# A change to a kernel

A Trainium2 kernel in raw Bass. Each change is traced through the code before it is run; then its result is given, and at the end why.

## The inputs

From the reference program:

~~~python
kernel_name = 'mk_hybrid_d1_jaxref_r8_8c681b'
~~~

The reference program's inputs, by name, type and shape:

~~~text
L0_attn_a_x: float32 [16, 256, 128]
L0_attn_a_gamma: float32 [1, 1, 128]
L0_attn_a_beta: float32 [1, 1, 128]
L0_attn_a_w_qkv: float32 [128, 384]
L0_attn_a_w_out: float32 [128, 128]
L0_attn_a_b_out: float32 [128]
L0_attn_b_w_qkv: float32 [384, 128]
L0_attn_b_b_qkv: float32 [384]
L0_attn_b_w_o: float32 [128, 128]
L0_attn_b_b_o: float32 [128]
L0_attn_b_w_iq: float32 [256, 128]
L0_attn_b_b_iq: float32 [256]
L0_attn_b_w_ik: float32 [64, 128]
L0_attn_b_b_ik: float32 [64]
L0_attn_b_w_iw: float32 [4, 128]
L0_attn_b_b_iw: float32 [4]
L0_ffn_Wr: float32 [128, 8]
L0_ffn_br: float32 [8]
L0_ffn_W1: float32 [8, 128, 512]
L0_ffn_b1: float32 [8, 512]
L0_ffn_W2: float32 [8, 512, 128]
L0_ffn_b2: float32 [8, 128]
~~~

## The kernel

This version passes the check below. Parts that the changes do not touch are left out, as marked.

~~~python
from contextlib import ExitStack
import numpy as np
import concourse.bass as bass
from concourse import mybir
F32 = mybir.dt.float32
BF16 = mybir.dt.bfloat16
I32 = mybir.dt.int32
U32 = mybir.dt.uint32
ALU = mybir.AluOpType
ACT = mybir.ActivationFunctionType
AX = mybir.AxisListType
P = 128
B, S, D = 16, 256, 128
C = S // P
T = B * C
TOKENS = B * S
HEADS, DIM_HEAD = 4, 32
IDX_HEADS, IDX_DIM, TOP_K = 4, 64, 32
E, F = 8, 512
FC = F // P
NT = T + E - 1
TURN = 6
TE_LEN = 8 * -(-NT // TURN)
EPS = 1e-5
ROW = 2 * D + E
NEG = -3.0e38
MAGIC = 1.5 * 2.0**23
W1_AT, W2_AT, B1_AT, B2_AT = 0, F, 2 * F, 2 * F + FC
W_LEN = 2 * F + FC + D
CONSTS = [("ident", P), ("blocks", P), ("tri", P), ("ones", P), ("cos", S), ("sin", S), ("slot1", P),
          ("tile", NT), ("turns", TE_LEN), ("down", E), ("keep", E * T), ("starts", T), ("col", T), ("part1", 1)]
CONST_AT, CONST_LEN = {}, 0
# ... lines 33 to 36 left out
    half = D // 2
# ... lines 38 to 59 left out
    def __init__(self, base, unroll=1, turn=0):
        self.base, self.unroll, self.turn = base, unroll, turn
    def item(self, lag):
        return self.base - lag + self.unroll * self.turn
    def slot(self, lag, ring):
        return (self.base - lag) % ring
    def lap(self, lag, ring):
        return (self.base - lag) // ring + self.unroll // ring * self.turn
    def on(self, lag, items):
        return not isinstance(self.turn, int) or 0 <= self.base - lag < items
def steps(eng, items, lag, head, unroll, ahead=0):
    turns = (items - ahead - head) // unroll
    for s in range(head):
        yield Step(s)
    with eng.Fori(0, turns) as turn:
        for k in range(unroll):
            yield Step(head + k, unroll, turn)
    for s in range(head + turns * unroll, items + lag):
        yield Step(s)
def after(eng, sem, count):
    if not isinstance(count, int) or count > 0:
        eng.wait_ge(sem, count)
def alone(eng, sem, count, passed):
    if not isinstance(count, int) or count > 0:
        eng.wait_ge(sem, count)
        eng.sem_inc(passed, 1)
def build(nc, x, w_attn, w_idx, w_experts, b1_cols, b2, w_router, cols, b_out, b_o, b_iw, b_r, consts, out):
    with ExitStack() as ctx:
        def sb(name, shape, dt=F32):
            return ctx.enter_context(nc.sbuf_tensor(name, shape, dt))
        def sem(name):
            return ctx.enter_context(nc.semaphore(name))
        def sems(name, n):
            return [sem(f"{name}{i}") for i in range(n)]
        bank = [ctx.enter_context(nc.psum_tensor(f"bank{i}", [P, 512], F32)) for i in range(8)]
        rows_dram = [nc.dram_tensor(f"rows{i}", [TOKENS, ROW], F32, kind="Internal").ap() for i in range(2)]
        x2_dram = nc.dram_tensor("x2", [NT * P, D], F32, kind="Internal").ap()
        X = sb("X", [P, T, D])
        cst = sb("cst", [P, CONST_LEN])
        WE = sb("WE", [P, E, W_LEN])
        WA = sb("WA", [P, 4 * D])
        WR = sb("WR", [P, E])
        COL = sb("COL", [P, 10])
        WB = sb("WB", [P, 10 * D])
        WVO = sb("WVO", [P, D])
# ... lines 105 to 107 left out
        rowc = sb("rowc", [1, C * (IDX_HEADS + E)])
# ... lines 109 to 111 left out
        xfT = [sb(f"xfT{i}", [P, S]) for i in range(2)]
# ... lines 113 to 117 left out
        def const(name):
            a, b = CONST_AT[name]
            return cst[:, a:b]
        ident, ones = const("ident"), const("ones")
# ... lines 122 to 157 left out
        G_RING, Y_RING = 6, 6
# ... lines 159 to 174 left out
        xb = [sb(f"xb{i}", [P, C, D]) for i in range(2)]
        xbT = [sb(f"xbT{i}", [P, S]) for i in range(2)]
        qk = [sb(f"qk{i}", [P, 4, S]) for i in range(2)]
        qr = [sb(f"qr{i}", [P, 2, S]) for i in range(2)]
        iq = [sb(f"iq{i}", [P, 2, S]) for i in range(2)]
        ik = [sb(f"ik{i}", [P, S]) for i in range(2)]
        vb = [sb(f"vb{i}", [P, C, D]) for i in range(2)]
        iw = [sb(f"iw{i}", [P, C, IDX_HEADS]) for i in range(2)]
        rel = [sb(f"rel{i}", [P, C, IDX_HEADS, S]) for i in range(2)]
        part = [sb(f"part{i}", [P, C, 2, S]) for i in range(2)]
        half_sum = [sb(f"half_sum{i}", [P, C, S]) for i in range(2)]
# ... lines 186 to 188 left out
        lg = [sb(f"lg{i}", [P, C, S]) for i in range(2)]
        lmax = sb("lmax", [P, C])
        lnb = [sb(f"lnb{i}", [P, C]) for i in range(2)]
        pr = lg
        psm = [sb(f"psm{i}", [P, C]) for i in range(2)]
        pinv = sb("pinv", [P, C])
        prT = [sb(f"prT{i}", [P, C, S]) for i in range(2)]
# ... lines 196 to 206 left out
        tails = []
# ... lines 208 to 215 left out
        b_ = {k: sem(f"b_{k}") for k in
              ("init", "bo", "wvo", "bvr", "st", "mv", "ve", "rs", "xb", "T", "xbT", "pj", "pje", "rp", "qr", "iwe",
               "idx", "rel", "prt", "hs", "s1", "wk", "v", "S", "ttr", "lnb", "exp", "PT", "prT", "PV", "pinv",
               "xbias", "fin", "pc")} | {"x": sems("b_x", 2)}
        def xrows(dram, b, lo, hi):
            return dram[bass.ds(b * S, S), lo:hi].rearrange("(c p) d -> p c d", p=P)
        def tiles(b):
            return bass.ds(b * C, C)
        def experts_of(engine, st):
            at = (st.base // TURN + st.turn) * 8
            _, values = nc.values_load_multi_w_load_instructions(
                te[0:1, bass.ds(at, TURN)], engines=(engine,), min_val=0, max_val=E - 1,
                skip_runtime_bounds_check_because="they were clamped to the last expert when they were written")
            return values
# ... lines 230 to 250 left out
            def store_rows(n, st, lag, x_of):
                t, dram = tails[n], rows_dram[n]
                b, r = st.item(lag), st.slot(lag, 2)
                sp.wait_ge(t["xf"], b + 1)
                sp.dma_start(xrows(dram, b, 0, D), xf[r][:, :, :]).then_inc(t["store"][r], 16)
                sp.wait_ge(t["x"], b + 1)
                sp.dma_start(xrows(dram, b, D, 2 * D), x_of(b, r)).then_inc(t["store"][r], 16)
                sp.wait_ge(t["lg"], b + 1)
                sp.dma_start(xrows(dram, b, 2 * D, ROW), logits[:, tiles(b), :]).then_inc(t["rest"], 16)
# ... lines 260 to 270 left out
        def _(pool):
# ... lines 272 to 279 left out
            def rstd(t, vpe, mv, rs, b, r):
                pool.wait_ge(t["mv"], b + 1)
                after(pool, t["rs"], b)
                pool.tensor_tensor(vpe[:, :], mv[r][:, :, 1], eps[:, :], ALU.add).then_inc(t["ve"], 1)
                pool.wait_ge(t["ve"], b + 1)
                after(pool, t["xf"] if "xf" in t else t["xb"], b - 1)
                pool.tensor_tensor(rs[r][:, :], vpe[:, :], mhalf[:, 0, 0:C], ALU.pow).then_inc(t["rs"], 1)
            pool.wait_ge(ld_w, 128)
            for st in steps(pool, B, 3, 7, 4, ahead=1):
                if st.on(1, B):
                    b, r = st.item(1), st.slot(1, 2)
                    pool.wait_ge(a_pt, b + 1)
                    pool.tensor_tensor(xres[r][:, :, :], xres[r][:, :, :],
                                       bout_bc[:, :].unsqueeze(1).to_broadcast([P, C, D]), ALU.add).then_inc(a_xres, 1)
                if st.on(3, B):
                    rstd(tails[0], vpe3, mv3, rs3, st.item(3), st.slot(3, 2))
            def experts_pool(n):
                f = ffns[n]
                for i in range(2):
                    pool.wait_ge(tails[n]["store"][i], 32 * (B // 2))
                pool.wait_ge(tails[n]["rest"], 16 * B)
                pool.wait_ge(rt["idx"], 3 * n + 2)
                for j in range(NT + G_RING):
                    if j < NT:
                        after(pool, f["y"], j + 1 - G_RING)
                        pool.indirect_dma_start(xg[j % G_RING][:, :], None, rows_dram[n],
                                                bass.IndirectOffsetOnAxis(ap=gidx[:, j:j + 1], axis=0)
                                                ).then_inc(f["g"][j % G_RING], 16)
                    k = j - G_RING
                    if n == 1 and k >= 0:
                        pool.wait_ge(f["y"], k + 1)
                        pool.indirect_dma_start(out, bass.IndirectOffsetOnAxis(ap=sidx[:, k:k + 1], axis=0),
                                                yo[k % Y_RING][:, :], None, bounds_check=TOKENS - 1,
                                                oob_is_err=False).then_inc(f["s"][k % Y_RING], 16)
            experts_pool(0)
            def gather_x(st, lag):
                b, r = st.item(lag), st.slot(lag, 2)
                after(pool, b_["xb"], b - 1)
                after(pool, b_["xbias"], b - 1)
                for c in range(C):
                    after(pool, b_["x"][r], 16 * C * st.lap(lag, 2))
                    pool.tensor_copy(pcur[r][:, c:c + 1], pidx[:, bass.ds(b * C + c, 1)]).then_inc(b_["pc"], 1)
                for c in range(C):
                    alone(pool, b_["pc"], C * b + c + 1, passed["pool"])
                    pool.indirect_dma_start(xin[r][:, c, :], None, x2_dram,
                                            bass.IndirectOffsetOnAxis(ap=pcur[r][:, c:c + 1], axis=0)
                                            ).then_inc(b_["x"][r], 16)
            for i in range(Y_RING):
                pool.wait_ge(ffns[0]["s"][i], 16 * len(range(i, NT, Y_RING)))
            pool.wait_ge(rt["idx"], 3)
            gather_x(Step(0), 0)
            pool.wait_ge(b_["bo"], 1)
            rstd(b_, vpe2, mv2, rs2, 0, 0)
            for st in steps(pool, B, 2, 6, 2, ahead=1):
                b, r = st.item(0), st.slot(0, 2)
                if st.on(-1, B):
                    gather_x(st, -1)
                    rstd(b_, vpe2, mv2, rs2, st.item(-1), st.slot(-1, 2))
                if st.on(0, B):
                    pool.wait_ge(b_["pje"], 8 * b + 7)
                    pool.tensor_tensor(qk[r][:, 0:2, :], qk[r][:, 0:2, :], const("cos").unsqueeze(1).to_broadcast([P, 2, S]),
                                       ALU.mult).then_inc(b_["rp"], 1)
                    pool.tensor_tensor(qk[r][:, 2:4, :], qk[r][:, 2:4, :], const("sin").unsqueeze(1).to_broadcast([P, 2, S]),
                                       ALU.mult).then_inc(b_["rp"], 1)
                    pool.wait_ge(b_["rp"], 2 * (b + 1))
                    after(pool, b_["S"], C * (b - 1))
                    pool.tensor_tensor(qr[r][:, :, :], qk[r][:, 0:2, :], qk[r][:, 2:4, :], ALU.add).then_inc(b_["qr"], 1)
                    after(pool, tails[1]["x"], b - 1)
                    pool.wait_ge(b_["x"][r], 16 * C * (st.lap(0, 2) + 1))
                    pool.tensor_tensor(xbias[r][:, :, :], xin[r], bo_bc[:, :].unsqueeze(1).to_broadcast([P, C, D]),
                                       ALU.add).then_inc(b_["xbias"], 1)
                if st.on(0, B):
                    for c in range(C):
                        pool.wait_ge(b_["prt"], C * b + c + 1)
                        after(pool, b_["s1"], C * (b - 1))
                        pool.tensor_tensor(half_sum[r][:, c, :], part[r][:, c, 0, :], part[r][:, c, 1, :],
                                           ALU.add).then_inc(b_["hs"], 1)
                if st.on(2, B):
                    rstd(tails[1], vpe3, mv3, rs3, st.item(2), st.slot(2, 2))
            experts_pool(1)
        @block.tensor
        def _(pe):
            def router(n, b, r, where):
                t = tails[n]
                pe.wait_ge(t["xfT"], b + 1)
                after(pe, t["lg"], b)
                pe.matmul(where, ones[0:1, :], rowc[:, C * IDX_HEADS:], start=True, stop=False)
                for c in range(C):
                    mm = pe.matmul(where[:, c * E:(c + 1) * E], xfT[r][:, c * P:(c + 1) * P], WR[:, :],
                                   start=False, stop=(c == C - 1))
                mm.then_inc(t["R"], 1)
            def turn_xf(n, b, r, where):
                t = tails[n]
                pe.wait_ge(t["xf"], b + 1)
                after(pe, t["xfT"], b)
                after(pe, t["lg"], b)
                for c in range(C):
                    mm = pe.transpose(where[:, c * P:(c + 1) * P], xf[r][:, c, :], ident)
                mm.then_inc(t["T"], 1)
            pe.wait_ge(ld_c, 16)
            pe.wait_ge(ld_w, 128)
            for st in steps(pe, B, 6, 7, 4, ahead=1):
# ... lines 382 to 395 left out
                if st.on(2, B):
                    p, q = st.item(2), st.slot(2, 2)
                    pe.wait_ge(a_cm, p + 1)
                    pe.matmul(bank[3][:, D:2 * D], cm[q][:, :], WA[:, 3 * D:4 * D], start=True, stop=True).then_inc(a_G, 1)
                if st.on(6, B):
                    router(0, st.item(6), st.slot(6, 2), bank[6][:, S:S + C * E])
# ... lines 402 to 434 left out
            def route_tensor(n):
                pe.wait_ge(rt["rtot"], n + 1)
                pe.matmul(bank[0][:, 0:E], const("tri"), rtot[:, :], start=True, stop=True)
                pe.matmul(bank[0][:, E:2 * E], ones, rtot[:, :], start=True, stop=True).then_inc(rt["tot"], 1)
                for c in range(T):
                    if c % 8 == 0:
                        pe.wait_ge(rt["slots"], 5 * n + c // 8 + 2)
                    mm = pe.matmul(bank[1][:, 0:2 * NT], oneh_slot[:, c, :],
                                   oneh_tile[:, c, :, :].rearrange("p a b -> p (a b)"), start=(c == 0), stop=(c == T - 1))
                mm.then_inc(rt["inv"], 1)
            def experts_tensor(n):
                f = ffns[n]
                pe.wait_ge(rt["idx"], 3 * n + 2)
                for st in steps(pe, NT, 2, 2 * TURN, TURN):
                    if st.on(0, NT):
                        j, r, g = st.item(0), st.slot(0, 2), st.slot(0, G_RING)
                        pe.wait_ge(f["g"][g], 16 * (st.lap(0, G_RING) + 1))
                        after(pe, f["xgT"], j - 1)
                        pe.transpose(bank[6 + r][:, 0:P], xg[g][:, 0:D], ident).then_inc(f["T"], 1)
                    if st.on(1, NT):
                        j, r = st.item(1), st.slot(1, 2)
                        pe.wait_ge(f["xgT"], j + 1)
                        pe.wait_ge(f["w1"], j + 1)
                        after(pe, f["hA"], 2 * (j - 1))
                        after(pe, f["hV"], 2 * (j - 1))
                        for k in range(FC):
                            mm = pe.matmul(bank[r + 2 * (k // 2)][:, k % 2 * P:(k % 2 + 1) * P],
                                           w1[r][:, k * P:(k + 1) * P], xgT[r][:, :], start=True, stop=True)
                            if k % 2:
                                mm.then_inc(f["H"], 1)
                    if st.on(2, NT):
                        j, r = st.item(2), st.slot(2, 2)
                        pe.wait_ge(f["hA"], 2 * (j + 1))
                        pe.wait_ge(f["hV"], 2 * (j + 1))
                        pe.wait_ge(f["w2"], j + 1)
                        after(pe, f["y"], j - 1)
                        for k in range(FC):
                            mm = pe.matmul(bank[4 + r][:, 0:D], hT[r][:, k, :], w2[r][:, k * D:(k + 1) * D],
                                           start=(k == 0), stop=(k == FC - 1))
                        mm.then_inc(f["Y"], 1)
# ... lines 475 to 479 left out
            pe.matmul(bank[2][:, 0:D], WB[:, 8 * D:9 * D], WB[:, 7 * D:8 * D], start=True, stop=True)
            pe.matmul(bank[3][:, 0:D], bv_rep[:, :], WB[:, 7 * D:8 * D], start=True, stop=True).then_inc(b_["wvo"], 1)
            pe.wait_ge(b_["init"], 1)
            pe.wait_ge(b_["bo"], 1)
            half = [bank[2][:, 0:S], bank[3][:, 0:S]]
            for st in steps(pe, B, 3, 6, 2, ahead=1):
                if st.on(0, B):
                    b, r = st.item(0), st.slot(0, 2)
                    pe.wait_ge(b_["xb"], b + 1)
                    after(pe, b_["iwe"], b)
                    after(pe, tails[1]["lg"], b - 3)
                    for c in range(C):
                        mm = pe.transpose(bank[5][:, c * P:(c + 1) * P], xb[r][:, c, :], ident)
                    mm.then_inc(b_["T"], 1)
                if st.on(1, B):
                    b, r = st.item(1), st.slot(1, 2)
                    pe.wait_ge(b_["qr"], b + 1)
                    after(pe, b_["ttr"], C * b)
                    for c in range(C):
                        pe.matmul(bank[6][:, c * S:(c + 1) * S], qr[r][:, 0, c * P:(c + 1) * P], qr[r][:, 1, :],
                                  start=True, stop=True).then_inc(b_["S"], 1)
                def project(lo, hi):
                    b, r = st.item(0), st.slot(0, 2)
                    for i in range(lo, hi):
                        after(pe, b_["pje"], 8 * b + i - 1)
                        pe.matmul(half[i % 2], WB[:, i * D:(i + 1) * D], xbT[r][:, :], start=True, stop=True).then_inc(b_["pj"], 1)
                if st.on(0, B):
                    pe.wait_ge(b_["xbT"], st.item(0) + 1)
                    project(0, 4)
                if st.on(2, B):
                    b, r = st.item(2), st.slot(2, 2)
                    after(pe, b_["prT"], b)
                    for c in range(C):
                        pe.wait_ge(b_["exp"], C * b + c + 1)
                        for k in range(C):
                            mm = pe.transpose(bank[4][:, c * S + k * P:c * S + (k + 1) * P], pr[r][:, c, k * P:(k + 1) * P], ident)
                    mm.then_inc(b_["PT"], 1)
                if st.on(0, B):
                    b, r = st.item(0), st.slot(0, 2)
                    project(4, 7)
                    pe.matmul(bank[5][:, S:S + C * IDX_HEADS], ones[0:1, :], rowc[:, 0:C * IDX_HEADS], start=True, stop=False)
                    for c in range(C):
                        mm = pe.matmul(bank[5][:, S + c * IDX_HEADS:S + (c + 1) * IDX_HEADS], xbT[r][:, c * P:(c + 1) * P],
                                       WB[:, 9 * D:9 * D + IDX_HEADS], start=False, stop=(c == C - 1))
                    mm.then_inc(b_["pj"], 1)
                def index_scores(c):
                    b, r = st.item(0), st.slot(0, 2)
                    for h in range(IDX_HEADS):
                        lo = IDX_DIM * (h % 2)
                        if h < 2:
                            after(pe, b_["rel"], 2 * (C * b + c - 1) + h + 1)
                        mm = pe.matmul(bank[h % 2][:, h // 2 * S:(h // 2 + 1) * S],
                                       iq[r][lo:lo + IDX_DIM, h // 2, c * P:(c + 1) * P], ik[r][lo:lo + IDX_DIM, :],
                                       start=True, stop=True)
                        if h >= 2:
                            mm.then_inc(b_["idx"], 1)
                if st.on(0, B):
                    index_scores(0)
                if st.on(2, B):
                    b, r = st.item(2), st.slot(2, 2)
                    pe.wait_ge(b_["prT"], b + 1)
                    after(pe, tails[1]["x"], b)
                    for c in range(C):
                        for k in range(C):
                            mm = pe.matmul(bank[7][:, c * D:(c + 1) * D], prT[r][:, c, k * P:(k + 1) * P], vb[r][:, k, :],
                                           start=(k == 0), stop=(k == C - 1))
                        mm.then_inc(b_["PV"], 1)
                if st.on(0, B):
                    b, r = st.item(0), st.slot(0, 2)
                    pe.wait_ge(b_["pje"], 8 * b + 6)
                    for c in range(C):
                        mm = pe.matmul(half[1][:, c * D:(c + 1) * D], xbT[r][:, c * P:(c + 1) * P], WVO[:, :],
                                       start=True, stop=True)
                    mm.then_inc(b_["pj"], 1)
                if st.on(3, B):
                    pe.wait_ge(b_["iwe"], st.item(0) + 1 if st.on(0, B) else B)
                    turn_xf(1, st.item(3), st.slot(3, 2), bank[5][:, 0:S])
                if st.on(0, B):
                    index_scores(1)
                if st.on(3, B):
                    router(1, st.item(3), st.slot(3, 2), bank[5][:, S + C * IDX_HEADS:S + C * IDX_HEADS + C * E])
            route_tensor(1)
            experts_tensor(1)
        @block.scalar
        def _(act):
            def xf_out(n, b, r, where):
                t = tails[n]
                act.wait_ge(t["T"], b + 1)
                after(act, t["R"], b - 1)
                act.activation(xfT[r][:, :], where, ACT.Copy).then_inc(t["xfT"], 1)
            def logits_out(n, b, where):
                t = tails[n]
                act.wait_ge(t["R"], b + 1)
                act.activation(logits[:, tiles(b), :], where.rearrange("p (c e) -> p c e", c=C), ACT.Copy).then_inc(t["lg"], 1)
            act.preload_act_table(ACT.Exp)
            act.wait_ge(ld_w, 128)
            act.wait_ge(a_coef, 4)
            for st in steps(act, B, 6, 7, 4, ahead=1):
                b, r = st.item(0), st.slot(0, 2)
                if st.on(0, B):
# ... lines 580 to 582 left out
                    act.activation(xaT[k][:, :], bank[2][:, 0:S], ACT.Identity, scale=COL[:, 0:1],
                                   bias=COL[:, 1:2]).then_inc(a_xaT, 1)
                if st.on(1, B):
                    p, q = st.item(1), st.slot(1, 2)
                    act.wait_ge(a_ekT, p + 1)
                    after(act, a_ctx, p - 1)
                    act.activation(ek[q][:, :, :], bank[5][:, 0:S].rearrange("p (c d) -> p c d", c=C), ACT.Copy).then_inc(a_ek, 1)
                if st.on(6, B):
                    logits_out(0, st.item(6), bank[6][:, S:S + C * E])
                if st.on(2, B):
                    p, q = st.item(2), st.slot(2, 2)
                    act.wait_ge(a_H, p + 1)
                    after(act, a_out, p - 1)
                    act.activation(Hs[q][:, :], bank[7][:, 0:D], ACT.Copy).then_inc(a_Hs, 1)
                if st.on(0, B):
                    act.wait_ge(a_kneg, b + 1)
# ... lines 599 to 616 left out
            def route_scalar(n):
                act.wait_ge(rt["sub"], n + 1)
                act.activation(r_b[:, :, :], r_a[:, :, :], ACT.Exp).then_inc(rt["exp"], 1)
            def experts_scalar(n):
                f = ffns[n]
                if n == 0:
                    act.wait_ge(ld_we, 48)
                act.wait_ge(rt["te"], n + 1)
                act.preload_act_table(ACT.Exp)
                for st in steps(act, NT, 2, 2 * TURN, TURN):
                    if st.base % TURN == 0 and st.on(0, NT):
                        experts = experts_of(mybir.EngineType.Activation, st)
                    if st.on(0, NT):
                        j, r = st.item(0), st.slot(0, 2)
                        after(act, f["H"], 2 * (j - 1))
                        act.activation(w1[r][:, :], WE[:, bass.ds(experts[st.base % TURN], 1), W1_AT:W1_AT + F
                                                       ].rearrange("p a w -> p (a w)"), ACT.Copy).then_inc(f["w1"], 1)
                        act.wait_ge(f["T"], j + 1)
                        act.activation(xgT[r][:, :], bank[6 + r][:, 0:P], ACT.Copy).then_inc(f["xgT"], 1)
                    if st.on(1, NT):
                        j, r = st.item(1), st.slot(1, 2)
                        act.wait_ge(f["w2"], j + 1)
                        act.wait_ge(f["H"], 2 * j + 1)
                        for k in range(FC // 2):
                            act.activation(hT[r][:, k, :], bank[r][:, k * P:(k + 1) * P], ACT.Relu,
                                           bias=w2[r][:, F + k:F + k + 1]).then_inc(f["hA"], 1)
                    if st.on(0, NT):
                        j, r, g = st.item(0), st.slot(0, 2), st.slot(0, G_RING)
                        act.wait_ge(f["neg"], j + 1)
                        after(act, f["y"], j + 1 - Y_RING)
                        act.activation(lexp[r][:, :], xg[g][:, 2 * D:ROW], ACT.Exp, bias=lneg[r][:, :],
                                       accum_out=lsum[st.slot(0, Y_RING)][:, :]).then_inc(f["exp"], 1)
            route_scalar(0)
            experts_scalar(0)
            act.wait_ge(b_["wvo"], 1)
            act.activation(WVO[:, :], bank[2][:, 0:D], ACT.Copy).then_inc(b_["init"], 1)
            act.preload_act_table(ACT.Exp)
            half = [bank[2][:, 0:S], bank[3][:, 0:S]]
            scale = float(D) ** -0.5
            for st in steps(act, B, 3, 6, 2, ahead=1):
                b, r = st.item(0), st.slot(0, 2)
                def projected(lo, hi):
                    for i in range(lo, hi):
                        act.wait_ge(b_["pj"], 9 * b + i + 1)
                        if i == 3:
                            after(act, b_["qr"], b - 1)
                        dst = iq[r][:, i, :] if i < 2 else ik[r][:, :] if i == 2 else qk[r][:, (0, 2, 1, 3)[i - 3], :]
                        act.activation(dst, half[i % 2], ACT.Identity, bias=COL[:, 2 + i:3 + i]).then_inc(b_["pje"], 1)
                if st.on(0, B):
                    act.wait_ge(b_["T"], b + 1)
                    after(act, b_["idx"], 2 * C * (b - 1))
                    act.activation(xbT[r][:, :], bank[5][:, 0:S], ACT.Copy).then_inc(b_["xbT"], 1)
                if st.on(2, B):
                    p, q = st.item(2), st.slot(2, 2)
                    for c in range(C):
                        act.wait_ge(b_["lnb"], C * p + c + 1)
                        after(act, b_["pinv"], p - 1)
                        act.activation(pr[q][:, c, :], lg[q][:, c, :], ACT.Exp, bias=lnb[q][:, c:c + 1], scale=scale,
                                       accum_out=psm[q][:, c:c + 1]).then_inc(b_["exp"], 1)
                if st.on(0, B):
                    projected(0, 4)
                if st.on(2, B):
                    act.wait_ge(b_["PT"], p + 1)
                    after(act, b_["PV"], C * (p - 1))
                    act.activation(prT[q][:, :, :], bank[4][:, :].rearrange("p (c k) -> p c k", c=C), ACT.Copy).then_inc(b_["prT"], 1)
                if st.on(0, B):
                    projected(4, 7)
                    act.wait_ge(b_["pj"], 9 * b + 8)
                    after(act, b_["wk"], C * (b - 1))
                    act.activation(iw[r][:, :, :],
                                   bank[5][:, S:S + C * IDX_HEADS].rearrange("p (c h) -> p c h", c=C),
                                   ACT.Copy).then_inc(b_["iwe"], 1)
                    after(act, b_["hs"], C * (b - 1))
                    act.wait_ge(b_["iwe"], b + 1)
                for c in range(C):
                    if st.on(0, B):
                        for i in range(2):
                            act.wait_ge(b_["idx"], 2 * (C * b + c) + i + 1)
                            act.activation(rel[r][:, c, i::2, :],
                                           bank[i][:, :].rearrange("p (h k) -> p h k", h=2), ACT.Relu).then_inc(b_["rel"], 1)
                        act.wait_ge(b_["rel"], 2 * (C * b + c + 1))
                        for h in range(2):
                            ins = act.activation(part[r][:, c, h, :], rel[r][:, c, h, :], ACT.Copy,
                                                 scale=iw[r][:, c, h:h + 1])
                        ins.then_inc(b_["prt"], 1)
                        if c == 0:
                            act.wait_ge(b_["pj"], 9 * (b + 1))
                            after(act, b_["PV"], C * (b - 1))
                            act.activation(vb[r][:, :, :], half[1].rearrange("p (c d) -> p c d", c=C), ACT.Copy).then_inc(b_["pje"], 1)
                    if c == 0 and st.on(3, B):
                        xf_out(1, st.item(3), st.slot(3, 2), bank[5][:, 0:S])
                if st.on(3, B):
                    logits_out(1, st.item(3), bank[5][:, S + C * IDX_HEADS:S + C * IDX_HEADS + C * E])
            route_scalar(1)
            experts_scalar(1)
        @block.vector
        def _(dve):
            def stats(t, x_of, stat, mv, b, r, free, count):
                spread(t, x_of, stat)
                aggregate(t, stat, mv, b, r, free, count)
            def spread(t, x_of, stat):
                for c in range(C):
                    ins = dve.bn_stats(stat[:, c, :], x_of(c))
                ins.then_inc(t["st"], 1)
            def aggregate(t, stat, mv, b, r, free, count):
                alone(dve, t["st"], b + 1, passed["dve"])
                alone(dve, free, count, passed["dve"])
                for c in range(C):
                    ins = dve.bn_aggr(mv[r][:, c, :], stat[:, c, :])
                ins.then_inc(t["mv"], 1)
            def normalise(t, key, x_of, dst, mv, rs, b, r):
                dve.wait_ge(t["rs"], b + 1)
                dve.wait_ge(t["mv"], b + 1)
                for c in range(C):
                    ins = dve.tensor_scalar(dst[:, c, :], x_of(c), mv[r][:, c, 0:1], rs[r][:, c:c + 1],
                                            ALU.subtract, ALU.mult)
                ins.then_inc(t[key], 1)
            def one_tile(b, c):
                return X[:, bass.ds(b * C + c, 1), :].rearrange("p a d -> p (a d)")
            per = T // 4
            def coefficients(g):
                cs = slice(g * per, (g + 1) * per)
                dve.wait_ge(a_pow, g + 1)
                dve.tensor_scalar(xs[:, 0, cs], r1[:, 0, cs], 1.0, None, ALU.add)
                dve.scalar_tensor_tensor(xs[:, 1, cs], mv1[:, cs, 0], -1.0, r1[:, 0, cs], ALU.mult, ALU.mult).then_inc(a_coef, 1)
# ... lines 742 to 757 left out
            def twice_normal(b, r):
                after(dve, a_T, b - 1)
                for c in range(C):
                    at = bass.ds(b * C + c, 1)
                    ins = dve.tensor_scalar(xa[r][:, c, :], one_tile(b, c), mv1[:, at, 0], r1[:, 1, at],
                                            ALU.subtract, ALU.mult)
                ins.then_inc(a_xa, 1)
# ... lines 765 to 810 left out
                def link(ins):
                    nonlocal count
                    count += 1
                    ins.then_inc(rt["v"], 1)
                    dve.wait_ge(rt["v"], count)
# ... lines 816 to 872 left out
            def experts_vector(n):
# ... lines 874 to 877 left out
                for st in steps(dve, NT, 2, 2 * TURN, TURN):
# ... lines 879 to 887 left out
                    if st.on(2, NT):
                        j, r, g, o = st.item(2), st.slot(2, 2), st.slot(2, G_RING), st.slot(2, Y_RING)
                        dve.wait_ge(f["exp"], j + 1)
                        after(dve, f["y"], j)
                        dve.reciprocal(gate[:, :], lsum[o][:, :]).then_inc(f["v"], 1)
                        dve.wait_ge(f["Y"], j + 1)
                        dve.tensor_tensor(yb[:, :], bank[4 + r][:, 0:D], w2[r][:, F + FC:F + FC + D], ALU.add).then_inc(f["v"], 1)
                    if st.on(0, NT):
                        j, r, g = st.item(0), st.slot(0, 2), st.slot(0, G_RING)
                        dve.wait_ge(f["g"][g], 16 * (st.lap(0, G_RING) + 1))
                        after(dve, f["exp"], j - 1)
                        dve.tensor_reduce(lneg[r][:, :], xg[g][:, 2 * D:ROW], AX.X, ALU.max, negate=True).then_inc(f["neg"], 1)
                        after(dve, f["v"], 2 * (j - 1))
                        dve.tensor_copy(w2[r][:, :], WE[:, bass.ds(experts[st.base % TURN], 1), W2_AT:W_LEN
# ... lines 902 to 910 left out
            dve.wait_ge(ld_wb, 32)
            dve.tensor_scalar(bv_rep[:, :], ones, COL[:, 9:10], None, ALU.mult).then_inc(b_["bvr"], 1)
            dve.wait_ge(b_["wvo"], 1)
            dve.tensor_tensor(bo_bc[:, :], bank[3][:, 0:D], bo_bc[:, :], ALU.add).then_inc(b_["bo"], 1)
            def stats_b(st, lag):
                b, r = st.item(lag), st.slot(lag, 2)
                alone(dve, b_["x"][r], 16 * C * (st.lap(lag, 2) + 1), passed["dve"])
                stats(b_, lambda c: xin[r][:, c, :], stat2, mv2, b, r, b_["xb"], b - 1)
            def normalise_b(b, r):
                after(dve, b_["T"], b - 1)
                normalise(b_, "xb", lambda c: xin[r][:, c, :], xb[r], mv2, rs2, b, r)
            stats_b(Step(0), 0)
            normalise_b(0, 0)
            scale = float(D) ** -0.5
            for st in steps(dve, B, 3, 6, 2, ahead=1):
                if st.on(1, B):
                    b, r = st.item(1), st.slot(1, 2)
                    for c in range(C):
                        dve.wait_ge(b_["hs"], C * b + c + 1)
                        dve.scalar_tensor_tensor(wk[:, c, :], rel[r][:, c, 2, :], iw[r][:, c, 2:3], half_sum[r][:, c, :],
                                                 ALU.mult, ALU.add).then_inc(b_["s1"], 1)
# ... lines 932 to 943 left out
                        for c in range(C):
                            alone(dve, b_["v"], 2 * C * (rounds * b + i) + c + 1, passed["dve"])
                            dve.match_replace(wk[:, c, :], m8[:, c, :], wk[:, c, :], NEG).then_inc(b_["v"], 1)
                if st.on(-1, B):
                    stats_b(st, -1)
                if st.on(1, B):
                    for c in range(C):
                        dve.wait_ge(b_["v"], 2 * C * (rounds * (b + 1) - 1) + C + c + 1)
                        dve.tensor_scalar(pen[:, c, :], wk[:, c, :], -1.0e38, -1.0e30, ALU.is_gt, ALU.mult).then_inc(b_["fin"], 1)
                    for c in range(C):
# ... lines 954 to 956 left out
                        dve.tensor_tensor_reduce(lg[r][:, c, :], bank[6][:, c * S:(c + 1) * S], pen[:, c, :], 1.0, -3.0e38,
                                                 ALU.add, ALU.max, lmax[:, c:c + 1]).then_inc(b_["ttr"], 1)
                    for c in range(C):
                        dve.wait_ge(b_["ttr"], C * b + c + 1)
                        dve.tensor_scalar(lnb[r][:, c:c + 1], lmax[:, c:c + 1], -scale, None, ALU.mult).then_inc(b_["lnb"], 1)
                if st.on(3, B):
# ... lines 963 to 968 left out
                if st.on(2, B):
                    b, r = st.item(2), st.slot(2, 2)
                    dve.wait_ge(b_["exp"], C * (b + 1))
                    dve.reciprocal(pinv[:, :], psm[r][:, :]).then_inc(b_["pinv"], 1)
                    dve.wait_ge(b_["pinv"], b + 1)
                    dve.wait_ge(b_["PV"], C * (b + 1))
                    dve.wait_ge(b_["xbias"], b + 1)
                    after(dve, tails[1]["store"][r], 32 * st.lap(2, 2))
                    for c in range(C):
# ... lines 978 to 984 left out
def kernel(**inputs):
# ... lines 986 to 988 left out
    def row(v):
        return np.ascontiguousarray(v).reshape(1, -1)
# ... lines 991 to 1022 left out
    aps = {k: nc.dram_tensor(k, v.shape, mybir.dt.from_np(v.dtype), kind="ExternalInput").ap() for k, v in arrays.items()}
    out = nc.dram_tensor("out", (TOKENS, D), F32, kind="ExternalOutput").ap()
# ... lines 1025 to 1028 left out
~~~

## The check

Each version is built for the chip and then run in the instruction-level simulator with its race detector on. The run must end, and the outputs must be finite and agree with the reference within bounds. A version can fail by a data race, a semaphore race, a deadlock, NaN or inf, wrong values, a read of memory that it has not written, or a refusal by the build. The simulator fills memory that was never written with NaN and refuses most reads of bytes that still belong to an earlier tile.

## Change 1, to the kernel above

~~~diff
--- before.py
+++ after.py
@@ -328,12 +328,12 @@
                 pool.wait_ge(ffns[0]["s"][i], 16 * len(range(i, NT, Y_RING)))
             pool.wait_ge(rt["idx"], 3)
             gather_x(Step(0), 0)
+            gather_x(Step(1), 0)
             pool.wait_ge(b_["bo"], 1)
             rstd(b_, vpe2, mv2, rs2, 0, 0)
-            for st in steps(pool, B, 2, 6, 2, ahead=1):
+            for st in steps(pool, B, 2, 6, 2, ahead=2):
                 b, r = st.item(0), st.slot(0, 2)
                 if st.on(-1, B):
-                    gather_x(st, -1)
                     rstd(b_, vpe2, mv2, rs2, st.item(-1), st.slot(-1, 2))
                 if st.on(0, B):
                     pool.wait_ge(b_["pje"], 8 * b + 7)
@@ -344,16 +344,17 @@
                     pool.wait_ge(b_["rp"], 2 * (b + 1))
                     after(pool, b_["S"], C * (b - 1))
                     pool.tensor_tensor(qr[r][:, :, :], qk[r][:, 0:2, :], qk[r][:, 2:4, :], ALU.add).then_inc(b_["qr"], 1)
+                    for c in range(C):
+                        pool.wait_ge(b_["prt"], C * b + c + 1)
+                        after(pool, b_["s1"], C * (b - 1))
+                        pool.tensor_tensor(half_sum[r][:, c, :], part[r][:, c, 0, :], part[r][:, c, 1, :],
+                                           ALU.add).then_inc(b_["hs"], 1)
                     after(pool, tails[1]["x"], b - 1)
                     pool.wait_ge(b_["x"][r], 16 * C * (st.lap(0, 2) + 1))
                     pool.tensor_tensor(xbias[r][:, :, :], xin[r], bo_bc[:, :].unsqueeze(1).to_broadcast([P, C, D]),
                                        ALU.add).then_inc(b_["xbias"], 1)
-                if st.on(0, B):
-                    for c in range(C):
-                        pool.wait_ge(b_["prt"], C * b + c + 1)
-                        after(pool, b_["s1"], C * (b - 1))
-                        pool.tensor_tensor(half_sum[r][:, c, :], part[r][:, c, 0, :], part[r][:, c, 1, :],
-                                           ALU.add).then_inc(b_["hs"], 1)
+                if st.on(-2, B):
+                    gather_x(st, -2)
                 if st.on(2, B):
                     rstd(tails[1], vpe3, mv3, rs3, st.item(2), st.slot(2, 2))
             experts_pool(1)
@@ -481,46 +482,18 @@
             pe.matmul(bank[3][:, 0:D], bv_rep[:, :], WB[:, 7 * D:8 * D], start=True, stop=True).then_inc(b_["wvo"], 1)
             pe.wait_ge(b_["init"], 1)
             pe.wait_ge(b_["bo"], 1)
-            half = [bank[2][:, 0:S], bank[3][:, 0:S]]
-            for st in steps(pe, B, 3, 6, 2, ahead=1):
-                if st.on(0, B):
+            for st in steps(pe, B, 4, 6, 2, ahead=1):
+                def project(pair):
                     b, r = st.item(0), st.slot(0, 2)
-                    pe.wait_ge(b_["xb"], b + 1)
-                    after(pe, b_["iwe"], b)
-                    after(pe, tails[1]["lg"], b - 3)
-                    for c in range(C):
-                        mm = pe.transpose(bank[5][:, c * P:(c + 1) * P], xb[r][:, c, :], ident)
-                    mm.then_inc(b_["T"], 1)
-                if st.on(1, B):
-                    b, r = st.item(1), st.slot(1, 2)
-                    pe.wait_ge(b_["qr"], b + 1)
-                    after(pe, b_["ttr"], C * b)
-                    for c in range(C):
-                        pe.matmul(bank[6][:, c * S:(c + 1) * S], qr[r][:, 0, c * P:(c + 1) * P], qr[r][:, 1, :],
-                                  start=True, stop=True).then_inc(b_["S"], 1)
-                def project(lo, hi):
-                    b, r = st.item(0), st.slot(0, 2)
-                    for i in range(lo, hi):
-                        after(pe, b_["pje"], 8 * b + i - 1)
-                        pe.matmul(half[i % 2], WB[:, i * D:(i + 1) * D], xbT[r][:, :], start=True, stop=True).then_inc(b_["pj"], 1)
-                if st.on(0, B):
-                    pe.wait_ge(b_["xbT"], st.item(0) + 1)
-                    project(0, 4)
-                if st.on(2, B):
-                    b, r = st.item(2), st.slot(2, 2)
-                    after(pe, b_["prT"], b)
-                    for c in range(C):
-                        pe.wait_ge(b_["exp"], C * b + c + 1)
-                        for k in range(C):
-                            mm = pe.transpose(bank[4][:, c * S + k * P:c * S + (k + 1) * P], pr[r][:, c, k * P:(k + 1) * P], ident)
-                    mm.then_inc(b_["PT"], 1)
-                if st.on(0, B):
-                    b, r = st.item(0), st.slot(0, 2)
-                    project(4, 7)
-                    pe.matmul(bank[5][:, S:S + C * IDX_HEADS], ones[0:1, :], rowc[:, 0:C * IDX_HEADS], start=True, stop=False)
-                    for c in range(C):
-                        mm = pe.matmul(bank[5][:, S + c * IDX_HEADS:S + (c + 1) * IDX_HEADS], xbT[r][:, c * P:(c + 1) * P],
-                                       WB[:, 9 * D:9 * D + IDX_HEADS], start=False, stop=(c == C - 1))
+                    after(pe, b_["pje"], 8 * b + 2 * (pair - 1))
+                    for i in (2 * pair, 2 * pair + 1):
+                        to = bank[2 + pair % 2][:, i % 2 * S:(i % 2 + 1) * S]
+                        if i < 7:
+                            mm = pe.matmul(to, WB[:, i * D:(i + 1) * D], xbT[r][:, :], start=True, stop=True)
+                        else:
+                            for c in range(C):
+                                mm = pe.matmul(to[:, c * D:(c + 1) * D], xbT[r][:, c * P:(c + 1) * P], WVO[:, :],
+                                               start=True, stop=True)
                     mm.then_inc(b_["pj"], 1)
                 def index_scores(c):
                     b, r = st.item(0), st.slot(0, 2)
@@ -534,7 +507,34 @@
                         if h >= 2:
                             mm.then_inc(b_["idx"], 1)
                 if st.on(0, B):
-                    index_scores(0)
+                    b, r = st.item(0), st.slot(0, 2)
+                    pe.wait_ge(b_["xb"], b + 1)
+                    after(pe, b_["iwe"], b)
+                    after(pe, tails[1]["xfT"], b - 3)
+                    for c in range(C):
+                        mm = pe.transpose(bank[5][:, c * P:(c + 1) * P], xb[r][:, c, :], ident)
+                    mm.then_inc(b_["T"], 1)
+                if st.on(1, B):
+                    b, r = st.item(1), st.slot(1, 2)
+                    pe.wait_ge(b_["qr"], b + 1)
+                    after(pe, b_["ttr"], C * b)
+                    for c in range(C):
+                        pe.matmul(bank[6][:, c * S:(c + 1) * S], qr[r][:, 0, c * P:(c + 1) * P], qr[r][:, 1, :],
+                                  start=True, stop=True).then_inc(b_["S"], 1)
+                if st.on(0, B):
+                    pe.wait_ge(b_["xbT"], st.item(0) + 1)
+                    project(0)
+                    project(1)
+                if st.on(2, B):
+                    b, r = st.item(2), st.slot(2, 2)
+                    after(pe, b_["prT"], b)
+                    for c in range(C):
+                        pe.wait_ge(b_["exp"], C * b + c + 1)
+                        for k in range(C):
+                            mm = pe.transpose(bank[4][:, c * S + k * P:c * S + (k + 1) * P], pr[r][:, c, k * P:(k + 1) * P], ident)
+                    mm.then_inc(b_["PT"], 1)
+                if st.on(0, B):
+                    project(2)
                 if st.on(2, B):
                     b, r = st.item(2), st.slot(2, 2)
                     pe.wait_ge(b_["prT"], b + 1)
@@ -546,18 +546,21 @@
                         mm.then_inc(b_["PV"], 1)
                 if st.on(0, B):
                     b, r = st.item(0), st.slot(0, 2)
-                    pe.wait_ge(b_["pje"], 8 * b + 6)
-                    for c in range(C):
-                        mm = pe.matmul(half[1][:, c * D:(c + 1) * D], xbT[r][:, c * P:(c + 1) * P], WVO[:, :],
-                                       start=True, stop=True)
+                    project(3)
+                    pe.matmul(bank[5][:, S:S + C * IDX_HEADS], ones[0:1, :], rowc[:, 0:C * IDX_HEADS], start=True, stop=False)
+                    for c in range(C):
+                        mm = pe.matmul(bank[5][:, S + c * IDX_HEADS:S + (c + 1) * IDX_HEADS], xbT[r][:, c * P:(c + 1) * P],
+                                       WB[:, 9 * D:9 * D + IDX_HEADS], start=False, stop=(c == C - 1))
                     mm.then_inc(b_["pj"], 1)
+                if st.on(4, B):
+                    router(1, st.item(4), st.slot(4, 2), bank[5][:, S + C * IDX_HEADS:S + C * IDX_HEADS + C * E])
+                if st.on(0, B):
+                    index_scores(0)
                 if st.on(3, B):
                     pe.wait_ge(b_["iwe"], st.item(0) + 1 if st.on(0, B) else B)
                     turn_xf(1, st.item(3), st.slot(3, 2), bank[5][:, 0:S])
                 if st.on(0, B):
                     index_scores(1)
-                if st.on(3, B):
-                    router(1, st.item(3), st.slot(3, 2), bank[5][:, S + C * IDX_HEADS:S + C * IDX_HEADS + C * E])
             route_tensor(1)
             experts_tensor(1)
         @block.scalar
@@ -651,17 +654,21 @@
             act.wait_ge(b_["wvo"], 1)
             act.activation(WVO[:, :], bank[2][:, 0:D], ACT.Copy).then_inc(b_["init"], 1)
             act.preload_act_table(ACT.Exp)
-            half = [bank[2][:, 0:S], bank[3][:, 0:S]]
             scale = float(D) ** -0.5
-            for st in steps(act, B, 3, 6, 2, ahead=1):
+            for st in steps(act, B, 4, 6, 2, ahead=1):
                 b, r = st.item(0), st.slot(0, 2)
-                def projected(lo, hi):
-                    for i in range(lo, hi):
-                        act.wait_ge(b_["pj"], 9 * b + i + 1)
+                def projected(pair):
+                    act.wait_ge(b_["pj"], 5 * b + pair + 1)
+                    for i in (2 * pair, 2 * pair + 1):
+                        src = bank[2 + pair % 2][:, i % 2 * S:(i % 2 + 1) * S]
                         if i == 3:
                             after(act, b_["qr"], b - 1)
-                        dst = iq[r][:, i, :] if i < 2 else ik[r][:, :] if i == 2 else qk[r][:, (0, 2, 1, 3)[i - 3], :]
-                        act.activation(dst, half[i % 2], ACT.Identity, bias=COL[:, 2 + i:3 + i]).then_inc(b_["pje"], 1)
+                        if i < 7:
+                            dst = iq[r][:, i, :] if i < 2 else ik[r][:, :] if i == 2 else qk[r][:, (0, 2, 1, 3)[i - 3], :]
+                            act.activation(dst, src, ACT.Identity, bias=COL[:, 2 + i:3 + i]).then_inc(b_["pje"], 1)
+                        else:
+                            after(act, b_["PV"], C * (b - 1))
+                            act.activation(vb[r][:, :, :], src.rearrange("p (c d) -> p c d", c=C), ACT.Copy).then_inc(b_["pje"], 1)
                 if st.on(0, B):
                     act.wait_ge(b_["T"], b + 1)
                     after(act, b_["idx"], 2 * C * (b - 1))
@@ -674,22 +681,27 @@
                         act.activation(pr[q][:, c, :], lg[q][:, c, :], ACT.Exp, bias=lnb[q][:, c:c + 1], scale=scale,
                                        accum_out=psm[q][:, c:c + 1]).then_inc(b_["exp"], 1)
                 if st.on(0, B):
-                    projected(0, 4)
+                    projected(0)
+                    projected(1)
                 if st.on(2, B):
                     act.wait_ge(b_["PT"], p + 1)
                     after(act, b_["PV"], C * (p - 1))
                     act.activation(prT[q][:, :, :], bank[4][:, :].rearrange("p (c k) -> p c k", c=C), ACT.Copy).then_inc(b_["prT"], 1)
                 if st.on(0, B):
-                    projected(4, 7)
-                    act.wait_ge(b_["pj"], 9 * b + 8)
+                    projected(2)
+                    projected(3)
+                    act.wait_ge(b_["pj"], 5 * (b + 1))
                     after(act, b_["wk"], C * (b - 1))
                     act.activation(iw[r][:, :, :],
                                    bank[5][:, S:S + C * IDX_HEADS].rearrange("p (c h) -> p c h", c=C),
                                    ACT.Copy).then_inc(b_["iwe"], 1)
-                    after(act, b_["hs"], C * (b - 1))
-                    act.wait_ge(b_["iwe"], b + 1)
+                if st.on(4, B):
+                    logits_out(1, st.item(4), bank[5][:, S + C * IDX_HEADS:S + C * IDX_HEADS + C * E])
                 for c in range(C):
                     if st.on(0, B):
+                        if c == 0:
+                            after(act, b_["hs"], C * (b - 1))
+                            act.wait_ge(b_["iwe"], b + 1)
                         for i in range(2):
                             act.wait_ge(b_["idx"], 2 * (C * b + c) + i + 1)
                             act.activation(rel[r][:, c, i::2, :],
@@ -699,14 +711,8 @@
                             ins = act.activation(part[r][:, c, h, :], rel[r][:, c, h, :], ACT.Copy,
                                                  scale=iw[r][:, c, h:h + 1])
                         ins.then_inc(b_["prt"], 1)
-                        if c == 0:
-                            act.wait_ge(b_["pj"], 9 * (b + 1))
-                            after(act, b_["PV"], C * (b - 1))
-                            act.activation(vb[r][:, :, :], half[1].rearrange("p (c d) -> p c d", c=C), ACT.Copy).then_inc(b_["pje"], 1)
                     if c == 0 and st.on(3, B):
                         xf_out(1, st.item(3), st.slot(3, 2), bank[5][:, 0:S])
-                if st.on(3, B):
-                    logits_out(1, st.item(3), bank[5][:, S + C * IDX_HEADS:S + C * IDX_HEADS + C * E])
             route_scalar(1)
             experts_scalar(1)
         @block.vector
@@ -923,6 +929,8 @@
             normalise_b(0, 0)
             scale = float(D) ** -0.5
             for st in steps(dve, B, 3, 6, 2, ahead=1):
+                if st.on(-1, B):
+                    stats_b(st, -1)
                 if st.on(1, B):
                     b, r = st.item(1), st.slot(1, 2)
                     for c in range(C):
@@ -944,8 +952,6 @@
                         for c in range(C):
                             alone(dve, b_["v"], 2 * C * (rounds * b + i) + c + 1, passed["dve"])
                             dve.match_replace(wk[:, c, :], m8[:, c, :], wk[:, c, :], NEG).then_inc(b_["v"], 1)
-                if st.on(-1, B):
-                    stats_b(st, -1)
                 if st.on(1, B):
                     for c in range(C):
                         dve.wait_ge(b_["v"], 2 * C * (rounds * (b + 1) - 1) + C + c + 1)
~~~

### Trace

1. The hunks, in order.
   - Pool prologue: `gather_x(Step(1), 0)` is added, `ahead=2`, and the in-loop `gather_x(st, -1)` goes (xin, pcur, b_x, b_pc).
   - Pool body: half_sum moves ahead of xbias, and `gather_x(st, -2)` comes after xbias.
   - PE head: projections become pairs, two per bank in banks 2 and 3, with one pj per pair. There are 5 pj per item instead of 9, and the loop lag is 4.
   - PE body: the bank 5 transposes wait on xfT instead of lg. The iw matmuls follow `project(3)`. `router(1, ...)` moves to lag 4, between the iw matmuls and `index_scores(0)`.
   - ACT: `projected(pair)`, with vb as i=7; `logits_out` at lag 4 straight after iwe; the hs and iwe waits move inside c==0.
   - DVE: `stats_b(st, -1)` moves to the front of the iteration.

2. Pool trips. `steps(pool, 16, 2, 6, 2, ahead=2)` gives turns=(16-2-6)//2=4: head 0..5, loop 6..13, tail 14..17. The gathers are 0 and 1 in front, then b+2 in trip b: head 2..7, loop 8..15. In the tail `on(-2)` is false at 14 (16 < 16 fails). Every item is gathered exactly once.

3. Does gather b+2 overwrite xin[r] while item b is being read? For item b+2 the waits are xb ≥ b+1 and xbias ≥ b+1. The first means normalise(b), the last DVE reader, is done, and stats(b) comes before it. The second is the addition issued just above. `after(pool, b_["x"][r], 16 * C * st.lap(-2, 2))` also holds for the earlier gather, so pcur[r] is free. For b=0: lap(-2)=1, wait 32, which is C*16 from gather 0. `alone` on pc counts 2(b+2)+c+1; gathers 0 and 1 gave 4, so 5 and 6 come next. The counts agree.

4. Does the moved stats_b overwrite stat2 too early, or make a cycle? Spread(b+1) follows normalise(b), which waits mv ≥ b+1, so the aggregate that reads stat2 is complete. DVE trip b now needs gather b+1 first, issued at the end of Pool trip b-1. That trip needs prt of b-1 (ACT and PE trip b-1), s1 ≥ 2(b-2) and x ≥ b-2, all of DVE trip b-1 or earlier. PE trip b-1 waits for xf of item b-4, made in DVE trip b-1, which, of the Pool trips, needs only Pool trip b-2. No edge runs back to DVE trip b. In trip 0, stats of item 1 needs gather 1, issued in the prologue, and Pool's rstd of item 1 needs that mv. No cycle in the printed lines; `experts_vector`, parts of the DVE loop and the SP loop are left out.

5. Projection pairs. `after(pe, b_["pje"], 8 * b + 2 * (pair - 1))`:
   - pair 0 waits 8b-2, so i=4,5 of item b-1 have left bank 2;
   - pair 1 waits 8b, so i=6,7 have left bank 3;
   - pair 2 waits 8b+2, pair 3 waits 8b+4.
   
   ACT waits pj ≥ 5b+pair+1, raised only after the last matmul of the bank, so PE is finished in that bank before ACT reads it. Two start=True matmuls share a bank, but each is a complete product on disjoint columns, so clearing the written-bits loses nothing. For i=7 the two halves are likewise complete products. ACT raises pje eight times per item, the eighth being vb. Pool's 8b+7 still covers i=3..6. The counts agree.

6. vb[r] of item b is written after PV ≥ 2(b-1), so item b-2 is read. PE issues that PV before `project(3)`, and its prT is written by ACT before `projected(2)`. No cycle, and no early overwrite.

7. Bank 5 at the start of trip b. The transposes wait iwe ≥ b and xfT ≥ b-3. ACT trip b-1 runs iwe, then logits_out(b-5), then xf_out(b-4). The Trainium skill's PSUM page describes the ScalarE queue as strict FIFO, so xfT of b-4 also stands behind the logits read. At b=4: xfT ≥ 1 is xf_out(0) of trip 3, with no logits read yet. This place holds.

8. Bank 5 later in trip b, PE side, in order: iw matmuls into columns S..S+7 (256..263) with `mm.then_inc(b_["pj"], 1)`, then immediately `router(1, st.item(4), ..., bank[5][:, S + C * IDX_HEADS:...])`, columns 264..279. ACT side: `act.wait_ge(b_["pj"], 5 * (b + 1))`, then the Copy out of bank[5][:, 256:264] that raises iwe. Question: what keeps the router's writes away from that read?

9. Router(b-4) waits for xfT ≥ b-3 and `after(pe, t["lg"], b)`, that is lg ≥ b-4. Take b=4, item 0: xfT ≥ 1 was already met at the head of the trip, and lg ≥ 0 is skipped. Take b=8, item 4: xfT ≥ 5 is already met; lg ≥ 4 is logits of item 3, raised in ACT trip 7. Neither value follows ACT's iwe of trip b. The only wait for it, `pe.wait_ge(b_["iwe"], st.item(0) + 1 ...)`, stands after `index_scores(0)`, in front of turn_xf. In the other direction, ACT's iw read needs only pj of the iw group; it does not wait for R. The R wait is in logits_out, after the read. So PE writes and an ACT read of bank 5, all 128 partitions, are unordered.

10. Do disjoint columns excuse it? The Trainium skill's PSUM page says that a TensorE write and a ScalarE read in one bank and quadrant collide even at disjoint columns, and that guarding must be by bank × quadrant. Before the change, the router followed turn_xf, which waited iwe, and xfT of that very item, so the iw read was over. The move took the router out from behind that wait. ACT usually has i=6 and vb to copy first, so the two may miss each other in time, but no semaphore enforces it.

11. Remaining bank 5 places. turn_xf (item b-3) waits lg ≥ b-3, so logits(b-4) has been read, and iwe ≥ b+1; safe. The iw matmuls follow xbT ≥ b+1 and the start waits; safe. In the tail, trips 16..19 have no iw read, so the router is clean there. The conflict spans trips 4..15.

12. ACT's rel writes keep hs ≥ 2(b-1) before them and iwe ≥ b+1 before the scaled copy; logits_out in front of them touches neither buffer. Lag 4 ends at trip 19, so logits of item 15 are produced: head 6, loop 6..13, tail 14..19.

13. Weighing: arithmetic, counts and progress appear sound. One fault stands, the router's write to bank 5 against ACT's iw read from trip 4 on, unordered on every schedule though overlapping only on some. The forecast is a PSUM bank conflict reported as a data race. The remaining doubt is whether the detector needs overlap in time.

Verdict before the run: it fails with a data race (chance of passing: 17 in 100).

### Result

The version failed with a data race.

~~~text
PsumBankConflict: PSUM bank conflict (core 0): Activation READ(bank5) and the earlier PE WRITE(bank5) both use PSUM bank 5, partitions 0-31, and nothing orders them: the earlier instruction is PE instruction #814 and engine Activation is only synchronized with PE instructions through #811.
Prior Instruction I-2640 :  PE Matmult out=[dt.float32@bank5_set+272:[[512, 128], [1, 8]]] in=[dt.float32@WR_set:[[8, 128], [1, 8]], dt.float32@xfT0_set+128:[[256, 128], [1, 128]]] start_tensor_calc=False stop_tensor_calc=True tile_size=(128, 128) tile_position=(0, 0)  update:S[bt_R]++1
Current Instruction I-4726 : ACT Activation wait:S[b_wk]>=6 out=[dt.float32@iw0_set:[[8, 128], [1, 8]]] in=[dt.float32@bank5_set+256:[[512, 128], [1, 8]], 0, 1, 0] func=ActivationFunctionType.Copy  update:S[b_iwe]++1
~~~

## Trying a fix

Steps 8 to 10 of the trace found it: PE #814, the moved `router(1, ...)` write at bank5+272 raising `bt_R`, is unordered with Activation's `iw0` read at bank5+256 raising `b_iwe`. Activation knows PE only through #811, so the router needs the iwe wait first.

~~~diff
--- before.py
+++ after.py
@@ -554,4 +554,5 @@
                     mm.then_inc(b_["pj"], 1)
                 if st.on(4, B):
+                    pe.wait_ge(b_["iwe"], st.item(0) + 1 if st.on(0, B) else B)
                     router(1, st.item(4), st.slot(4, 2), bank[5][:, S + C * IDX_HEADS:S + C * IDX_HEADS + C * E])
                 if st.on(0, B):
~~~

The wait at `b + 1` puts every router write after the iw read; tail trips wait for B, already reached. ACT raises iwe after `projected(3)` and pj, before it waits for R or idx, so no cycle appears in the printed lines. The router stays ahead of `turn_xf`, which needs its logits. The remaining risk is a hidden fault in the reordered Pool, DVE or left-out SP lines. Chance of passing: 86 in 100.

The patched version passed the check.

The pass confirms the missing order between router and iw read; the patched version was not run on a chip. It cures the fault. It gives up an overlap: `index_scores(0)`, in banks 0 and 1, now also stands behind ACT's iw copy. The forecast's "before it waits for R or idx" is false for idx: `after(act, b_["idx"], 2 * C * (b - 1))` precedes iwe, though it asks only for item b-2. No other printed place needs mending.

## Why change 1 failed

The deciding rule, in the message and the Trainium skill's PSUM page, is that two engines' accesses to one bank and quadrant must be ordered even at disjoint columns. In the original kernel the router stood behind `turn_xf` and its `iwe` wait. The page measured TensorE writes colliding with ScalarE reads, so an overlap harms a chip too; such a run was not made.

The trace in hindsight. Steps 8 to 10 decided it. Step 9 is false in "The only wait for it": the head of trip b+1 has `after(pe, b_["iwe"], b)`, which asks the same b+1; that too comes later than the router, so the finding stands. Its "needs only pj of the iw group" also passes over the `wk` wait in front of that read, which does not order the router either. Step 4's absence of a cycle, with "needs only Pool trip b-2", rested on left-out DVE lines; the patched version ran to its end with the Pool and DVE hunks unchanged. The doubt in step 13, whether overlap in time is needed, is settled: the message objects because "nothing orders them".

To carry over. When a matmul group is moved past another group in the same PSUM bank and quadrant, check that a semaphore the reader of either group has waited on, at the read or earlier, is raised after both groups, or that the later group is ordered after that read, by its own wait or through a chain of waits; disjoint columns do not help.
